# A change to a kernel

A Trainium2 kernel in raw Bass. Each change is traced through the code before it is run; then its result is given, and at the end why.

## The inputs

From the reference program:

~~~python
kernel_name = 'mk_xattn_ffn_d2_seqx_r4_8ca3ec'
~~~

The reference program's inputs, by name, type and shape:

~~~text
x: float32 [64, 128, 256]
ctx_1024: float32 [64, 128, 256]
L0_xattn_Wq: float32 [256, 256]
L0_xattn_bq: float32 [256]
L0_xattn_Wk: float32 [256, 256]
L0_xattn_bk: float32 [256]
L0_xattn_Wv: float32 [256, 256]
L0_xattn_bv: float32 [256]
L0_xattn_Wo: float32 [256, 256]
L0_xattn_bo: float32 [256]
L0_ffn_ln1_w: float32 [256]
L0_ffn_ln1_b: float32 [256]
L0_ffn_ln2_w: float32 [256]
L0_ffn_ln2_b: float32 [256]
L0_ffn_smha_sim: float32 [256, 8]
L0_ffn_smha_gates: float32 [8]
L0_ffn_q_proj: float32 [8, 256, 128]
L0_ffn_k_proj: float32 [8, 256, 128]
L0_ffn_v_proj: float32 [8, 256, 128]
L0_ffn_o_proj: float32 [8, 128, 256]
L0_ffn_moe_sim: float32 [256, 8]
L0_ffn_moe_gates: float32 [8]
L0_ffn_w1: float32 [8, 256, 256]
L0_ffn_w2: float32 [8, 256, 256]
L1_xattn_Wq: float32 [256, 256]
L1_xattn_bq: float32 [256]
L1_xattn_Wk: float32 [256, 256]
L1_xattn_bk: float32 [256]
L1_xattn_Wv: float32 [256, 256]
L1_xattn_bv: float32 [256]
L1_xattn_Wo: float32 [256, 256]
L1_xattn_bo: float32 [256]
L1_ffn_router_w: float32 [8, 256]
L1_ffn_router_b: float32 [8]
L1_ffn_expert_w: float32 [8, 256, 256]
L1_ffn_expert_b: float32 [8, 256]
~~~

## The kernel

This version passes the check below. Parts that the changes do not touch are left out, as marked.

~~~python
from collections import namedtuple
from contextlib import ExitStack
import numpy as np
import concourse.bass as bass
from concourse import mybir
F32 = mybir.dt.float32
F32R = mybir.dt.float32r
BF16 = mybir.dt.bfloat16
U32 = mybir.dt.uint32
I32 = mybir.dt.int32
ALU = mybir.AluOpType
ACT = mybir.ActivationFunctionType
AX = mybir.AxisListType
P = 128
C = 256
KT = C // P
# ... lines 17 to 19 left out
HID = 128
# ... lines 21 to 45 left out
    def __init__(self, nc, before=None):
        self.nc, self.before = nc, before
# ... lines 48 to 108 left out
def layouts(a):
# ... lines 110 to 130 left out
    return {
# ... lines 132 to 136 left out
        "weights0": attention_weights(*(w.T for w in L0)),
# ... lines 138 to 144 left out
        pe.matmul(S.bank[bank], S.before16, S.before16.unsqueeze(1).broadcast_to([P, 4, P]), start=True, stop=True)
# ... lines 146 to 177 left out
def attention_pieces(S, W):
    raw = S.raw[:, 0:4 * KT * C].rearrange("p (w k c) -> p w k c", w=4, k=KT)
    return [(W.hi[:, w], W.lo[:, w], raw[:, w]) for w in range(4)]
# ... lines 181 to 192 left out
def sum_columns(pe, S, R, X):
    pe.wait_ge(X.ones_ready, 1)
    for k in range(KT):
        last = pe.matmul(route_banks(S)[3], X.ones[:], R.raw[:, k, :], start=k == 0, stop=k == KT - 1)
# ... lines 197 to 204 left out
def dot_router(pe, S, R, X, p):
    pe.wait_ge(X.xT_kept, p + 1)
    wait(pe, X.dotsT_kept, p - 1)
    for k in range(KT):
        last = pe.matmul(route_banks(S)[1][p % 2], R.raw[:, k, :], X.xT[:, p % 2, k, :], start=k == 0, stop=k == KT - 1)
# ... lines 210 to 243 left out
def attention(nc, S, L, ctx_dram, W, bias, counted, load_next, signals, first, next_norms, next_table, x_dram=None, R=None, X=None):
# ... lines 245 to 250 left out
    with ExitStack() as mem:
# ... lines 252 to 307 left out
        with nc.Block() as block:
# ... lines 309 to 504 left out
            def _(act):
# ... lines 506 to 566 left out
                if first:
                    act.wait_ge(S.weights_loaded, 16)
# ... lines 569 to 598 left out
                act.activation(S.warm[:], S.one, next_table)
            @block.vector
            def _(dve):
                def rest_n(p, b):
                    dve.wait_ge(nhi_ready, p + 1)
                    dve.tensor_tensor(nT[1][:, b], nT_ps(p), nT[0][:, b].bitcast(F32), ALU.subtract).then_inc(nlo_ready, 1)
                def keep_v(p, b):
                    dve.wait_ge(v_made, p + 1)
                    wait(dve, pv_done, UP * (p - 1))
                    by_head = lambda v: v.rearrange("p (e h d) -> p e h d", e=2, d=D)
                    for s in range(2):
                        places = v_pad[:, b, s].rearrange("p (e x) -> p e x", e=2)[:, :, 0:2 * UH * 32]
                        last = dve.tensor_tensor(places.rearrange("p e (h c) -> p e h c", c=32)[:, :, :, 0:D],
                                                 by_head(v_ps[:, s, :]), by_head(bias.v), ALU.add)
                    last.then_inc(v_ready, 1)
                def row_max(p, k):
                    s, u = divmod(k, UNITS)
                    dve.wait_ge(scores_ready, 2 * p + s + 1)
                    dve.tensor_reduce(neg_max[:, s, u, :], score_bank[s][u], AX.X, ALU.min).then_inc(max_ready, 1)
                def keep_p(p, k):
                    dve.wait_ge(pT_made, UP * p + k + 1)
                    wait(dve, pv_done, UP * p + k - UNITS + 1)
                    s, u = divmod(k, UNITS)
                    dve.tensor_copy(probsT[:, u], pT_ps[s][u]).then_inc(pT_ready, 1)
                def invert(p, s):
                    dve.wait_ge(exp_done, UP * p + (s + 1) * UNITS)
                    wait(dve, recip_spread, 2 * p + s - 1)
                    dve.reciprocal(recip[:, s], sums[:, s].rearrange("p m h e -> p m (h e)")).then_inc(recip_done, 1)
                def keep_o(p, s):
                    n = 2 * p + s
                    dve.wait_ge(pv_done, UP * p + (s + 1) * UNITS)
                    dve.wait_ge(recip_turned, n + 1)
                    wait(dve, o_done, n - 1)
                    dve.tensor_copy(o_raw[:, s].rearrange("p z c -> p (z c)"), S.bank[5]).then_inc(o_kept, 1)
                def residual(p):
                    dve.wait_ge(y_made, 2 * p + 2)
                    dve.wait_ge(bo_added, p + 1)
                    two = S.x[:, bass.ds(2 * p, 2), :]
                    dve.tensor_tensor(two, y_ps, two, ALU.add).then_inc(x_done, 1)
                def stats(p):
                    dve.wait_ge(x_done, p + 1)
                    for s in range(2):
                        n = 2 * p + s
                        last = dve.bn_stats(S.stats[:, n, :], S.x[:, n, :])
                    last.then_inc(stats_done, 1)
                def step(p, b):
                    for s in range(2):
                        before = (p, 0) if s else (p - 1, 1)
                        exists = s == 1 or not is_(p, 0)
                        extra = first and isinstance(p, int) and p < HEAD
                        if s == 0 and not (is_(p, 0) or is_(p, 1)):
                            residual(p - 2)
                        row_max(p, UNITS * s)
                        if exists:
                            invert(*before)
                            keep_p(before[0], UNITS * before[1] + 2)
                        if s == 0 and more(p, 2):
                            rest_n(p + 2, b)
                        row_max(p, UNITS * s + 1)
                        if exists:
                            keep_p(before[0], UNITS * before[1] + 3)
                        row_max(p, UNITS * s + 2)
                        if s == 1 and not (is_(p, 0) or is_(p, 1)):
                            stats(p - 2)
                        keep_p(p, UNITS * s)
                        row_max(p, UNITS * s + 3)
                        keep_p(p, UNITS * s + 1)
                        if exists:
                            keep_o(*before)
                        if s == 0 and more(p, 1):
                            keep_v(p + 1, 1 - b)
                        if extra:
                            if s == 1:
                                measure(3 * p + 1)
                            measure(3 * p + 2 * s)
                            arrived(p, s)
                def rest_w(n):
                    hi, lo, src = pieces[BY_ORDER[n]]
                    dve.wait_ge(whi_ready, n + 1)
                    dve.tensor_tensor(lo, src, hi.bitcast(F32), ALU.subtract).then_inc(wlo_ready, 1)
# ... lines 679 to 684 stand in the diff
                    if (p, s) == (1, 0):
                        dve.wait_ge(late_root, 2)
                        shift_by(dve, S, second, S.shift, S.rstd).then_inc(late_ready, 1)
                    if (p, s) == (7, 0):
                        dve.wait_ge(S.x_measured, 2 + 4 + 20)
                        mean_steps(late_chain, S, third)
                        var_steps(late_chain, S, third)
# ... lines 692 to 697 stand in the diff
                if not first:
# ... lines 699 to 706 stand in the diff
                rest_w(2)
                rest_w(3)
                if not first:
                    mean_steps(late_chain, S, late)
                    var_steps(late_chain, S, late)
                    dve.wait_ge(late_root, 1)
                    shift_by(dve, S, late, S.shift, S.rstd).then_inc(late_ready, 1)
# ... lines 714 to 728 stand in the diff
                keep_p(NP - 1, UP - 1)
                residual(NP - 2)
                invert(NP - 1, 1)
                dve.wait_ge(stats_done, NP - 2)
                dve.wait_ge(n_ready, NP)
                mean_steps(chain, S, early)
                if not first:
                    keep_sums(dve, S, X)
                keep_o(NP - 1, 1)
                var_steps(chain, S, early)
                stats(NP - 2)
                dve.wait_ge(next_root, 1)
                chain.then(dve.reciprocal(S.rstd[:, early], S.root[:, early]))
                if next_norms == 2:
                    second_steps(chain, S, early)
                    dve.wait_ge(next_root, 2)
                    chain.then(dve.reciprocal(S.rstd2[:, early], S.root[:, early]))
                    chain.then(dve.tensor_tensor(S.rstd2[:, early], S.rstd2[:, early], S.rstd[:, early], ALU.mult))
                    shift_by(dve, S, early, S.shift2, S.rstd2)
                if first:
                    shift_by(dve, S, early, S.shift, S.rstd)
                else:
                    describe(dve, S, X, early)
                    offsets(dve, S, R, X, 0)
                residual(NP - 1)
                stats(NP - 1)
                dve.wait_ge(stats_done, NP)
            @block.gpsimd
            def _(pool):
                def rest_c(p, b):
                    pool.wait_ge(chi_ready, p + 1)
                    hi, lo = (t[:, b].rearrange("p k t -> p (k t)") for t in cT)
                    pool.tensor_tensor(lo, ctx_in[:, b], hi.bitcast(F32), ALU.subtract).then_inc(clo_ready, 1)
                def split_q(p):
                    pool.wait_ge(q_ready, p + 1)
                    wait(pool, scores_ready, 2 * p)
                    flat = q_sb[:].rearrange("p k t -> p (k t)")
                    for e in range(2):
                        last = pool.tensor_tensor(q_half[:, e].rearrange("p k t -> p (k t)"), flat,
                                                  S.head_half[:, e:e + 1].broadcast_to([P, KT * 2 * P]), ALU.mult)
                    last.then_inc(halves_ready, 1)
                def add_bo(p):
                    pool.wait_ge(n_ready, p + 1)
                    for s in range(2):
                        n = 2 * p + s
                        last = pool.tensor_tensor(S.x[:, n, :], S.x[:, n, :], bias.o[:], ALU.add)
                    last.then_inc(bo_added, 1)
                def spread(p, s):
                    pool.wait_ge(recip_done, 2 * p + s + 1)
                    wait(pool, recip_turned, 2 * p + s - 1)
                    narrow = recip[:, s].rearrange("p m g -> p (m g)").unsqueeze(2).broadcast_to([P, KT * 2 * UH, D])
                    pool.tensor_tensor(recip_wide[:, s].rearrange("p m (g d) -> p (m g) d", d=D), narrow,
                                       S.one.unsqueeze(2).broadcast_to([P, KT * 2 * UH, D]), ALU.mult).then_inc(recip_spread, 1)
                def normalize(p, s):
                    n = 2 * p + s
                    pool.wait_ge(o_kept, n + 1)
                    wait(pool, y_made, 2 * p)
                    wait(pool, o_ready, n)
                    hi, lo = (t[:, s].rearrange("p k t -> p (k t)") for t in oT)
                    pool.tensor_tensor(o_sb[:], o_raw[:, s, 0, :], o_raw[:, s, 1, :], ALU.mult)
                    pool.tensor_tensor(hi, o_raw[:, s, 0, :], o_raw[:, s, 1, :], ALU.mult).then_inc(o_done, 1)
                    pool.wait_ge(o_done, n + 1)
                    pool.tensor_tensor(lo, o_sb[:], hi.bitcast(F32), ALU.subtract).then_inc(o_ready, 1)
                def step(p, b):
                    if not is_(p, 0):
                        normalize(p - 1, 0)
                        spread(p - 1, 1)
                    if more(p, 2):
                        rest_c(p + 2, b)
                    add_bo(p)
                    if not is_(p, 0):
                        normalize(p - 1, 1)
                    spread(p, 0)
                    if more(p, 1):
                        split_q(p + 1)
                    if first and is_(p, 0):
                        root(second, 2)
                    if first and is_(p, 7):
                        root(third, 3)
                def root(at, n):
# ... lines 809 to 1761 left out
def routed_experts(nc, S, L, W, R, X, bias_dram, out_dram, signals):
# ... lines 1763 to 1775 left out
    with ExitStack() as mem:
# ... lines 1777 to 1794 left out
        room = S.raw[:, E * KT * C:].rearrange("p (n c) -> p n c", n=2)
# ... lines 1796 to 1815 left out
        with nc.Block() as block:
# ... lines 1817 to 1939 left out
            def _(act):
                def round_w(e):
                    act.activation(W.hi[:, :, e, :], W.raw[:, e], ACT.Copy).then_inc(M.whi_ready, 1)
# ... lines 1943 to 1992 left out
            def _(dve):
# ... lines 1994 to 2095 left out
                def rest_w(e):
                    dve.wait_ge(M.whi_ready, e + 1)
                    tt(W.lo[:, :, e, :], W.raw[:, e], W.hi[:, :, e, :].bitcast(F32), ALU.subtract).then_inc(M.wlo_ready, 1)
# ... lines 2099 to 2120 left out
                    wait(dve, M.dense_added, n if e else 0)
                    row = S.x[:, SORTED + j, :]
                    dve.scalar_tensor_tensor(row, dense_bank[n // 2 % 2][:, C * (e % 2):C * (e % 2 + 1)], gate[:, j, e:e + 1], row,
                                             ALU.mult, ALU.add).then_inc(M.dense_added, 1)
                for j in range(DENSE):
                    for e in range(E):
                        if e == 4 and j + 2 < DENSE:
                            rest_m(j + 2)
                        add_expert(j, e)
                def combine(t):
                    b = t % NB
                    dve.wait_ge(M.y_made, t + 1)
                    dve.scalar_tensor_tensor(tile[:, b, 0:C], y_ps[t % NT], tile[:, b, C + 2:C + 3], tile[:, b, 0:C],
                                             ALU.mult, ALU.add).then_inc(M.y_ready, 1)
                for t in range(TILES):
                    rest_m(DENSE + t)
                    if t:
                        combine(t - 1)
                combine(TILES - 1)
            @block.gpsimd
            def _(pool):
                pool.wait_ge(late_step, VAR_STEPS)
                pool.tensor_tensor(S.rstd[:, late], S.var[:, late], S.minus_half[:, 0:1].broadcast_to([P, 4]), ALU.pow
                                   ).then_inc(late_root, 1)
                pool.wait_ge(X.meta, 3)
                for s in range(SORTED):
                    if s == GS:
                        pool.wait_ge(X.meta, 6)
                    if s % GS == 0:
                        pool.wait_ge(M.slots_ready, s // GS + 1)
                        pool.wait_ge(M.weighed, 3 * (s // GS + 1))
                    pool.indirect_dma_start(sorted_rows, bass.IndirectOffsetOnAxis(slots[:, s:s + 1], 0),
                                            S.rows[:, s, :], None).then_inc(M.scattered_most if s == SORTED - 5 else M.scattered, 16)
                for t in range(TILES):
                    b = t % NB
                    pool.wait_ge(M.y_ready, t + 1)
                    pool.indirect_dma_start(out_rows, bass.IndirectOffsetOnAxis(tile[:, b, ROW - 1:ROW].bitcast(U32), 0),
                                            tile[:, b, 0:C], None, bounds_check=TOKENS - 1, oob_is_err=False
                                            ).then_inc(sent[b], 16)
def load_x(dma, S, a, n, begin=0, end=CHUNK):
    at = slice(n * CHUNK + begin, n * CHUNK + end)
    dma.dma_start(S.x[:, at, :], a["x"][at].rearrange("s t c -> t s c")).then_inc(S.x_loaded[n], 16)
def x_stats(dve, S, n, begin, count, loads=1):
    dve.wait_ge(S.x_loaded[n], 16 * loads)
    for s in range(n * CHUNK + begin, n * CHUNK + begin + count):
        last = dve.bn_stats(S.stats[:, s, :], S.x[:, s, :])
    last.then_inc(S.x_measured, 1)
def setup(nc, S, a, gates, R):
    loaded, columns_loaded, gates_loaded = S.sem("setup_loaded"), S.sem("columns_loaded"), S.sem("gates_loaded")
    S.weights_loaded, S.rows_loaded = S.sem("weights0_loaded"), S.sem("rows_loaded")
    S.x_loaded = [S.sem(f"x{n}_loaded") for n in range(S.n_seq // CHUNK)]
    S.x_measured = S.sem("x_measured")
    first, S.others = slice(0, CHUNK // 2), slice(CHUNK // 2, CHUNK)
    step, worked, squared, made, rooted = (S.sem(f"setup_{n}") for n in ("step", "worked", "squared", "made", "rooted"))
    chunk_step, chunk_root, gate_step = S.sem("chunk_step"), S.sem("chunk_root"), S.sem("gates_step")
    rows = lambda begin, end: (S.row_tile[:, begin:end], a["rows"][begin:end].partition_broadcast(P))
    S.load_rows = lambda dma: dma.dma_start(*rows(FIRST_ROWS, sum(w for _, w in ROWS))).then_inc(S.rows_loaded, 16)
    attention_gate, mlp_gate = gates
    gate_chains = []
    def finish_attention_gate(dve):
        gate_chains.append(Norm(dve, gate_step))
        dve.wait_ge(rooted, 4)
        normalize_gate(dve, gate_chains[0], attention_gate)
    def finish_mlp_gate(dve):
        chain = gate_chains[0]
        chain.dve = dve
        normalize_gate(dve, chain, mlp_gate)
        hi, lo = R.split[:, :, 0:E], R.split[:, :, E:2 * E]
        chain.then(dve.tensor_copy(hi, R.raw[:]))
        chain.then(dve.tensor_tensor(lo, R.raw[:], hi.bitcast(F32), ALU.subtract))
    def measure_others(dve, chain):
        x_stats(dve, S, 0, CHUNK // 2, CHUNK // 2, 2)
        dve.wait_ge(S.x_measured, 2)
        mean_steps(chain, S, S.others)
        var_steps(chain, S, S.others)
    S.finish_mlp_gate, S.measure_others = finish_mlp_gate, measure_others
    with nc.sbuf_tensor("setup_ones", [P, P], F32) as ones, nc.Block() as block:
        @block.sync
        def _(sp):
            sp.dma_start(S.columns[:], a["columns"]).then_inc(columns_loaded, 16)
# ... lines 2201 to 2210 stand in the diff
                act.activation(G.norm[:], G.norm[:], ACT.Sqrt).then_inc(rooted, 1)
            act.wait_ge(gates_loaded, 16)
            for G in gates:
                act.activation(G.gates[:], G.gates[:], ACT.Exp, scale=-1.0).then_inc(rooted, 1)
        @block.tensor
        def _(pe):
            for n, G in enumerate(gates):
                pe.wait_ge(worked, n + 2)
                pe.matmul(S.bank[n][:, 0:KT * E], ones[:], G.work[:].rearrange("p k e -> p (k e)"),
                          start=True, stop=True).then_inc(squared, 1)
        @block.vector
        def _(dve):
            chain, chunk = Norm(dve, step), Norm(dve, chunk_step)
            dve.memset(ones[:], 1.0).then_inc(worked, 1)
            dve.wait_ge(columns_loaded, 16)
            for G in gates:
                dve.tensor_tensor(G.work[:], G.sim[:], G.sim[:], ALU.mult).then_inc(worked, 1)
            for n, G in enumerate(gates):
                measure_gate(dve, chain, G, S.bank[n], squared, n)
            x_stats(dve, S, 0, 0, CHUNK // 2)
            dve.wait_ge(S.x_measured, 1)
            mean_steps(chunk, S, first)
            var_steps(chunk, S, first)
            finish_attention_gate(dve)
            dve.wait_ge(chunk_root, 1)
            shift_by(dve, S, first, S.shift, S.rstd)
        @block.gpsimd
        def _(pool):
            pool.wait_ge(loaded, 2 * 16)
            pool.wait_ge(chunk_step, VAR_STEPS)
            pool.tensor_tensor(S.rstd[:, first], S.var[:, first], S.minus_half[:, 0:1].broadcast_to([P, CHUNK // 2]), ALU.pow
                               ).then_inc(chunk_root, 1)
def program(nc, a, out):
    with ExitStack() as mem:
        def sb(name, shape, dt=F32):
            return mem.enter_context(nc.sbuf_tensor(name, shape, dt))
        S = Named()
        S.n_seq = a["x"].shape[0]
        S.sem = lambda name: mem.enter_context(nc.semaphore(name))
        S.bank = [mem.enter_context(nc.psum_tensor(f"bank{n}", [P, 512], F32))[:] for n in range(8)]
        S.rows = sb("x_all", [P, S.n_seq, ROW])
        S.x = S.rows[:, :, 0:C]
        S.stats = sb("stats", [P, S.n_seq, 6])
        S.mean, S.var, S.root = (sb(n, [P, S.n_seq]) for n in ("mean", "var", "root"))
        S.rstd, S.rstd2 = sb("rstd", [P, S.n_seq]), sb("rstd2", [P, S.n_seq])
        S.shift, S.shift2 = S.var, S.root
        S.raw = sb("raw_weights", [P, 2 * E * KT * C])
        S.ffn_normed = sb("ffn_normed", [P, 2, C])
        S.carrier, S.warm = sb("carrier", [P, 2]), sb("warm", [P, 1])
        def parts(tile, widths):
            ends = np.cumsum(widths)
            return [tile[:, int(e) - w:int(e)] for e, w in zip(ends, widths)]
        shapes = {n: c.shape[1:] for n, c in constants().items()}
        widths = [int(np.prod(s)) for s in shapes.values()]
        S.constants = sb("constants", [P, sum(widths)])
        c = dict(zip(shapes, parts(S.constants, widths)))
        S.ident, S.hidden, S.head_half, S.minus_half = c["ident"], c["hidden"], c["head_half"], c["minus_half"]
        S.one = c["one"]
        S.mask_q16, S.mask_k16, S.mask_count_k16, S.late_q16, S.late_k16, S.before16 = (
            c[n].bitcast(BF16) for n in ("mask_q", "mask_k", "mask_count_k", "late_q", "late_k", "before"))
        S.region, S.token, S.tiles = c["region"], c["token"], c["tiles"]
        S.rank, S.euler = (c[n].rearrange("p (s e) -> p s e", e=E) for n in ("rank", "euler"))
        S.row_tile = sb("rows", [P, sum(w for _, w in ROWS)])
        row = dict(zip([n for n, _ in ROWS], parts(S.row_tile, [w for _, w in ROWS])))
        S.columns = sb("columns", [P, KT * sum(w for _, w in COLUMNS)])
        column = dict(zip([n for n, _ in COLUMNS], parts(S.columns, [KT * w for _, w in COLUMNS])))
        by_expert = lambda name: column[name].rearrange("p (k e) -> p k e", k=KT)
        def gate(name, split):
            return named(sim=by_expert(f"{name}_sim"), work=sb(f"{name}_work", [P, KT, E]), norm=sb(f"{name}_norm", [P, E]),
                         split=sb(f"{name}_split", [P, KT, 2 * E], F32R)[:] if split else None, gates=row[f"{name}_gates"])
        B = {L: named(q=column[f"{L}_bq"], k=column[f"{L}_bk"], v=row[f"{L}_bv"], o=row[f"{L}_bo"])
             for L in ("L0_xattn", "L1_xattn")}
        ln1, ln2 = ((row[f"L0_ffn_{n}_w"], row[f"L0_ffn_{n}_b"]) for n in ("ln1", "ln2"))
        attention_gate, mlp_gate = gate("L0_ffn_smha", False), gate("L0_ffn_moe", True)
        R = named(raw=by_expert("L1_ffn_router_w"), split=sb("router_split", [P, KT, 2 * E], F32R)[:],
                  bias=row["L1_ffn_router_b"])
        hs_dram = nc.dram_tensor("hs", a["x"].shape, F32).ap()
        def weights(own, name, shape):
            return [own.enter_context(nc.sbuf_tensor(f"{name}_{part}", shape, F32R)) for part in ("hi", "lo")]
        weights_loaded = [S.sem(f"weights{n}_loaded") for n in range(1, 5)]
        def load_weights(n):
            def start(dma):
                source = a[f"weights{n}"]
                dma.dma_start(S.raw[:, 0:source.shape[1]], source).then_inc(weights_loaded[n - 1], 16)
                return weights_loaded[n - 1], 16
# ... lines 2296 to 2302 left out
        with ExitStack() as own:
# ... lines 2304 to 2310 left out
            raw = S.raw[:, 0:E * KT * 3 * HID].rearrange("p (e k w) -> p e k w", e=E, k=KT)
            raw_o = S.raw[:, E * KT * 3 * HID:].rearrange("p (e c) -> p e c", e=E)
            gate_columns = [t[1][:, :, Q3:] for t in (W.hi, W.lo)]
            W.pieces = ([(*gate_columns, attention_gate.sim)]
                        + [(W.hi[e][:, :, 0:Q3], W.lo[e][:, :, 0:Q3], raw[:, e]) for e in (1, 3, 0, 2, 5, 4, 7, 6)]
# ... lines 2316 to 2319 left out
        with ExitStack() as own:
            W = Named()
            W.hi, W.lo = weights(own, "W2", [P, 2, E, KT, C])
            raw = S.raw[:].rearrange("p (w e k c) -> p w e k c", w=2, e=E, k=KT)
            W.pieces = [(W.hi[:, w, e], W.lo[:, w, e], raw[:, w, e]) for e in range(E) for w in range(2)]
# ... lines 2325 to 2334 left out
        with ExitStack() as own:
            W = Named()
            W.hi, W.lo = weights(own, "W4", [P, KT, E, C])
            W.raw = S.raw[:, 0:E * KT * C].rearrange("p (e k c) -> p e k c", e=E, k=KT)
# ... lines 2339 to 2354 left out
~~~

## The check

Each version is built for the chip and then run in the instruction-level simulator with its race detector on. The run must end, and the outputs must be finite and agree with the reference within bounds. A version can fail by a data race, a semaphore race, a deadlock, NaN or inf, wrong values, a read of memory that it has not written, or a refusal by the build. The simulator fills memory that was never written with NaN and refuses most reads of bytes that still belong to an earlier tile. The race detector takes semaphore waits and drains, with what follows from them, as order. Queue order serves between TensorE's matmuls and transposes, except in the row-tile case below; on another engine it does not order a compute instruction's write after an earlier compute instruction's read, whatever the distance. It also counts as data races, when nothing orders them, two engines on one PSUM bank and 32-partition quadrant, reads included; two matmuls from different row tiles of one tiling mode into one bank and quadrant; and two Pool instructions in which different Q7 cores both read or both write the same 16 partitions, the cores being counted from each operand's start partition. A wait on an engine's compute instruction covers its earlier compute instructions. Most reads of SBUF or PSUM bytes last written under another tensor's name are refused, padding included.

## Change 1, to the kernel above

~~~diff
--- before.py
+++ after.py
@@ -679,6 +679,8 @@
                 late_chain = Norm(dve, late_step)
                 def arrived(p, s):
                     if (p, s) == (0, 0):
+                        x_stats(dve, S, 2, 4, 4)
+                        dve.wait_ge(S.x_measured, 2 + 4 + 1)
                         mean_steps(late_chain, S, second)
                     if (p, s) == (0, 1):
                         var_steps(late_chain, S, second)
@@ -692,6 +694,8 @@
                     if (p, s) == (8, 1):
                         dve.wait_ge(late_root, 3)
                         shift_by(dve, S, third, S.shift, S.rstd).then_inc(late_ready, 1)
+                    if (p, s) == (9, 1):
+                        S.finish_mlp_gate(dve)
                 def measure(n):
                     if n < 20:
                         x_stats(dve, S, 3 + n // 4, 2 * (n % 4), 2)
@@ -699,8 +703,6 @@
                     dve.memset(v_pad[:], 0.0).then_inc(v_cleared, 1)
                     dve.memset(X.ones16[:], 1.0)
                     dve.memset(X.ones[:], 1.0).then_inc(X.ones_ready, 1)
-                if first:
-                    S.finish_mlp_gate(dve)
                 rest_w(0)
                 rest_w(1)
                 rest_n(0, 0)
@@ -714,15 +716,14 @@
                 dve.wait_ge(v_cleared, 1)
                 if first:
                     S.measure_others(dve, late_chain)
+                    x_stats(dve, S, 1, 0, 4)
+                    x_stats(dve, S, 1, 4, 4)
                 keep_v(0, 0)
                 rest_n(1, 1)
                 if first:
                     dve.wait_ge(late_root, 1)
                     shift_by(dve, S, S.others, S.shift, S.rstd).then_inc(late_ready, 1)
-                    for n in (1, 2):
-                        x_stats(dve, S, n, 0, 4)
-                        x_stats(dve, S, n, 4, 4)
-                    dve.wait_ge(S.x_measured, 2 + 4)
+                    x_stats(dve, S, 2, 0, 4)
                 pairs(dve, step, True)
                 chain = Norm(dve, next_step)
                 keep_p(NP - 1, UP - 2)
@@ -2201,10 +2202,10 @@
             sp.dma_start(*rows(0, 3 * E)).then_inc(gates_loaded, 16)
             load_x(sp, S, a, 0, 0, CHUNK // 2)
             sp.dma_start(S.constants[:], a["constants"]).then_inc(loaded, 16)
+            sp.dma_start(S.raw[:, 0:4 * KT * C], a["weights0"]).then_inc(S.weights_loaded, 16)
             sp.wait_ge(loaded, 2 * 16)
         @block.scalar
         def _(act):
-            act.dma_start(S.raw[:, 0:4 * KT * C], a["weights0"]).then_inc(S.weights_loaded, 16)
             act.dma_start(*rows(3 * E, FIRST_ROWS)).then_inc(loaded, 16)
             for n, G in enumerate(gates):
                 act.wait_ge(step, 2 * n + 2)
~~~

### Trace

1. The diff, hunk by hunk.
 - `arrived(0, 0)` gains `x_stats(dve, S, 2, 4, 4)` and a wait for `S.x_measured` 7. It touches `S.x`, `S.stats`, `x_loaded[2]` and `x_measured`.
 - `arrived` gains a case `(9, 1)` that calls `S.finish_mlp_gate(dve)`. It touches the gate chain, `mlp_gate`, `R.raw` and `R.split`.
 - The early `if first: S.finish_mlp_gate(dve)` before `rest_w(0)` goes.
 - After `S.measure_others`, both halves of chunk 1 are measured before `keep_v(0, 0)`. After the `shift_by` of `S.others`, only `x_stats(dve, S, 2, 0, 4)` remains, and the wait for 6 goes.
 - In `setup`, the DMA of `weights0` into `S.raw` moves from the ACT queue to the SP queue, with the same `S.weights_loaded` increment of 16.

2. Does the constant 7 fit the increments? Each `x_stats` call ends with one `.then_inc(S.x_measured, 1)`, always on the Vector engine. The `setup` call gives 1, and `measure_others` gives 2 and waits for 2. Chunk 1 gives 3 and 4, and the first half of chunk 2 gives 5. In `step(0, b)` with s = 0, `measure(3 * p + 2 * s)` is `measure(0)`, which runs before `arrived(0, 0)` and gives 6. The new `x_stats` gives 7, and the wait is for 2 + 4 + 1 = 7. The count is exact, so it is neither stuck nor early.

3. Does the later wait still fit? `(7, 0)` waits for 2 + 4 + 20 = 26. For p = 0 the measures are 0 at s = 0, then 1 and 2 at s = 1. For p = 3 they are 9, 10 and 11. For p = 6 they are 18, 19 and 20, of which 20 is cut by `if n < 20`. By `(7, 0)` all twenty have been issued, and the others number 2 + 2 + 1 + 1 = 6. The total is 26, as before.

4. Can a different increment meet a wait on `x_measured`? All printed increments are on the Vector engine. The Trainium skill's PSUM page calls the VectorE queue strict FIFO and says that engine-attached updates fire on completion. The wait for 7 is met only by the seventh increment. The wait for 2 in `measure_others` precedes the issue of chunk 1's `x_stats`, so the moved calls cannot meet it. No semaphore race arises here.

5. Are the statistics of `second` complete and visible before `mean_steps(late_chain, S, second)`? The last producer is now the new `x_stats`, directly in front. The Vector engine page warns that a same-engine read after write is not safe without a semaphore. The added `dve.wait_ge(S.x_measured, 2 + 4 + 1)` is that wait, and it covers the earlier `bn_stats` too. The exact range of `second` is left out. The old code had chunks 1 and 2 complete at this point, and the new code has the same sixteen rows complete: chunk 1 at 3 and 4, chunk 2 at 5 and 7.

6. Can the delayed read of chunk 2 collide with a write of the same rows of `S.x`? `CHUNK` is 8 if the halves of 4 cover a chunk, so chunk 2 holds sequences 16 to 23. Pool's `add_bo(p)` writes sequences 2p and 2p + 1, which reaches 16 at p = 8, after `n_ready` 9. At p = 0 of the Vector loop Pool can run ahead only as its waits allow. `spread(0, 0)` waits `recip_done` 1, which `invert(0, 0)` raises in the s = 1 half, after `arrived(0, 0)`. Pool's `add_bo(1)` therefore already stands behind those reads, and `add_bo(8)` far behind them. `residual` is on the Vector engine, first at p = 2, and a write after a read there would need a wait. The wait for 7 lies between them. Closed.

7. Is the chunk 1 read safe in the same way without the old wait for 6? Sequences 8 to 15 are first written by `add_bo(4)`, behind the same `spread` wait. The Vector engine later waits for 7, before any `residual`. Closed by that line.

8. Can `x_stats(dve, S, 1, ...)` before `keep_v(0, 0)` hang? It waits for `x_loaded[1]` 16. The issuing lines for chunks 1 and 2 are left out. The old code needed chunks 1 and 2 before `pairs`, thus before any `row_max`, so those loads cannot depend on scores being consumed. The new risk is a load held until `keep_v(0, 0)`, `rest_n(1, 1)` or the `shift_by` of `S.others`. No printed line makes such a dependence: `load_x` has no wait of its own, and `v_ready` and `nlo_ready` are for the tensor path. Nothing printed closes a cycle.

9. Does `late_root` 1 still arrive? `measure_others` runs `mean_steps` and `var_steps` on `late_chain` before the moved reads, so `late_step` advances at the same place. The shift of `S.others` still waits for `late_root` 1 and then increments `late_ready` once. The order second, then third at `(0, 0)`, `(1, 0)`, `(7, 0)`, `(8, 1)` is unchanged, and so are the chain counts.

10. Is `arrived(9, 1)` reached? It needs `isinstance(p, int) and p < HEAD`. The value of `HEAD` is left out. The existing case `(8, 1)` shows that it is at least 9. If it were 9, `mlp_gate.split` would stay unwritten and a later read would fail. The step takes a buffer index `b` alternating over pairs, with `rest_n(p + 2, b)` and `keep_v(p + 1, 1 - b)`, so a peeled head of even length suits a two-pair loop. That points to 10 or more but does not prove it.

11. Is `finish_mlp_gate` complete when late? It sets `chain.dve = dve` and continues `gate_chains[0]` on `gate_step`, a semaphore that lives in `mem`. The printed users of this chain are `finish_attention_gate` and this function. The square roots and exponentials of ACT were covered by `dve.wait_ge(rooted, 4)` earlier on the same engine. The `late_chain` uses another semaphore, so interleaving alters neither count.

12. Are its inputs intact at pair 9, and its outputs unread until then? `mlp_gate.sim` and `R.raw` lie in `S.columns`, and the gates lie in the first 3E columns of `S.row_tile`. `S.load_rows` writes only from `FIRST_ROWS` on, and `rows(3 * E, FIRST_ROWS)` shows that this lies beyond 3E. `work`, `norm` and `split` have their own tensors in `mem`. The first attention has `first` set, and `keep_sums`, `describe` and `offsets`, which take `R`, run only in the other branch. The gate's readers belong to later phases outside this block. The body of `normalize_gate` is left out, and the removed place was already inside the attention block.

13. Does the removal leave `rest_w(0)` without an order? It waits `whi_ready` 1 itself and uses `pieces`, not gate data. Nothing there leaned on the removed call.

14. Is `weights0` on SP sound? The destination, source and increment are the same, and an SP load to SBUF is legal HWDGE use. The printed consumer wait is `act.wait_ge(S.weights_loaded, 16)`, and `rest_w` follows through `whi_ready`. The semaphore receives only this DMA's 16, so the full count marks this data landed, as the DMA page requires. `loaded` still gets 16 from the constants and 16 from the ACT rows, so `sp.wait_ge(loaded, 2 * 16)` is met.

15. Weighing: the counts agree, the read of the new statistics is fenced, and the DMA keeps its semaphore. The riskiest new access is `mean_steps` on `second` right after the late `bn_stats`, closed by the wait for 7. The remaining doubts are the unseen `HEAD` and the issue place of chunk 1's load, and no printed line turns either into a fault. The forecast is a pass.

Verdict before the run: it passes the check (chance of passing: 84 in 100).

### Result

The version passed the check. It also gave the right result on a Trainium2 chip.

## Why change 1 passed

A near version failed with a data race:

~~~text
RaceCondition: Single-core race (core 0)
READ(stats) without proper synchronization with prior op WRITE(stats) which is DVE instruction #68, but this READ is only synchronized with DVE instructions through #67.
Prior Instruction I-5838 : DVE BNStats wait:S[x2_loaded]>=16 out=[dt.float32@stats_set+120:[[384, 128], [1, 6]]] in=[dt.float32@x_all_set+5200:[[16640, 128], [1, 256]]] 
Current Instruction I-5843 : DVE TensorTensor wait:S[x_measured]>=6 out=[dt.float32@mean_set+8:[[64, 128], [1, 16]]] in=[dt.float32@stats_set+49:[[384, 128], [6, 16]], dt.float32@stats_set+52:[[384, 128], [6, 16]]] op=AluOpType.add  update:S[L0_late_step]++1
~~~

From that version to this one:

~~~diff
--- before.py
+++ after.py
@@ -681,5 +681,5 @@
                     if (p, s) == (0, 0):
                         x_stats(dve, S, 2, 4, 4)
-                        dve.wait_ge(S.x_measured, 2 + 4)
+                        dve.wait_ge(S.x_measured, 2 + 4 + 1)
                         mean_steps(late_chain, S, second)
                     if (p, s) == (0, 1):
~~~

The riskiest place is `mean_steps(late_chain, S, second)` directly behind the new `x_stats(dve, S, 2, 4, 4)`.

Increments of `x_measured` up to there are: 1 from `setup`, 1 from `measure_others`, 2 for chunk 1, 1 for the first half of chunk 2, 1 from `measure(0)`, and the seventh from the new `x_stats`. `dve.wait_ge(S.x_measured, 2 + 4 + 1)` waits for that seventh, so all the statistics are ordered before the read.

The near version waited for `2 + 4`, which `measure(0)` meets. Its message shows this: the `TensorTensor` with `wait:S[x_measured]>=6` reads sixteen rows of `stats`, `[6, 16]`, and is synchronized only through instruction #67. The `BNStats` #68 writes at `stats_set+120`, which is 20 * 6, so sequence 20, the first row of chunk 2's second half. It lies inside the sixteen sequences starting at 8 (`mean_set+8`).

The original kernel's wait for `2 + 4` was correct because all four calls for chunks 1 and 2 came before it and `measure(0)` after.

The deciding rule is in the Vector engine page: the DRAIN does not make a same-engine read after write safe; a semaphore wait does. The message applies it. The passing run on the chip agrees.

The trace in hindsight. The forecast was right. Steps 2 and 5 decided it: seven increments, and the wait for the seventh in front of the read.

Step 12 is false in "`keep_sums`, `describe` and `offsets`, which take `R`": of these only `offsets(dve, S, R, X, 0)` takes it; the others are called with `S` and `X`. Its conclusion for those calls stands, since all run only when `first` is not set: `keep_sums` under `if not first:`, the other two in the `else` branch.

The message settles two left-out values: `second` starts at 8 and spans 16 sequences (step 5), and sequence 20 as chunk 2's fifth makes `CHUNK` 8 (step 6). Step 10 guessed an even peel because `HEAD` is not printed; the pass makes it likely that `(9, 1)` is reached. Steps 8 and 12 rested on left-out loads and readers; the pass shows no fault there.

To carry over. When Vector statistics calls are moved across a counted wait, recount every increment on that semaphore, including interleaved ones such as `measure(0)`, and check that the wait before the reader reaches the last producer, since Vector queue order alone does not make the read safe.
